# A change to a kernel

A Trainium2 kernel in Tile for eight cores. Each change is traced through the code before it is run; then its result is given, and at the end why.

## The inputs

From the reference program:

~~~python
kernel_name = 'mk_perceiver_d1_seqx_r2_9a9650'
~~~

The reference program's inputs, by name, type and shape, before any split over the cores:

~~~text
x: bfloat16 [16, 64, 512]
ctx_768: bfloat16 [16, 1601, 384]
L0_xattn_ln1_g: bfloat16 [512]
L0_xattn_ln1_b: bfloat16 [512]
L0_xattn_ln2_g: bfloat16 [384]
L0_xattn_ln2_b: bfloat16 [384]
L0_xattn_Wq: bfloat16 [512, 512]
L0_xattn_bq: bfloat16 [512]
L0_xattn_Wk: bfloat16 [384, 512]
L0_xattn_bk: bfloat16 [512]
L0_xattn_Wv: bfloat16 [384, 512]
L0_xattn_bv: bfloat16 [512]
L0_xattn_Wo: bfloat16 [512, 512]
L0_xattn_bo: bfloat16 [512]
L0_attn_Wq: bfloat16 [512, 512]
L0_attn_bq: bfloat16 [512]
L0_attn_Wk: bfloat16 [512, 512]
L0_attn_bk: bfloat16 [512]
L0_attn_Wv: bfloat16 [512, 512]
L0_attn_bv: bfloat16 [512]
L0_attn_Wo: bfloat16 [512, 512]
L0_attn_bo: bfloat16 [512]
L0_attn_rel_emb: bfloat16 [1023, 32]
L0_ffn_W1: bfloat16 [2048, 512]
L0_ffn_b1: bfloat16 [2048]
L0_ffn_W2: bfloat16 [512, 2048]
L0_ffn_b2: bfloat16 [512]
~~~

## The kernel

This version passes the check below.

~~~python
import concourse.bass as bass
import concourse.tile as tile
from concourse import mybir
from concourse.replica_groups import get_dma_mask_from_physical, logical_to_physical_core_id
ACT = mybir.ActivationFunctionType
ALU = mybir.AluOpType
AX = mybir.AxisListType
ENG = mybir.EngineType
BF = mybir.dt.bfloat16
F32 = mybir.dt.float32
CORES = ("core_a", "core_b", "hbm")
GROUP = [list(range(8))]
ORDER = ((0, 0), (1, 0), (0, 1), (1, 1), (2, 0), (3, 0), (2, 1), (3, 1))
def input_shard_spec():
    return {
        "x": (CORES, None, None),
        "ctx_768": (CORES, None, None),
        "L0_ffn_W1": (CORES, None),
        "L0_ffn_W2": (None, CORES),
    }
def kernel(tc, ins, outs):
    nc = tc.nc
    with (
        tc.sbuf_pool(name="sb", bufs=1) as sb,
        tc.psum_pool(name="ps", bufs=1) as ps,
    ):
        with tc.manual_schedule(engines={ENG.PE, ENG.DVE, ENG.Activation, ENG.Pool}):
            fin, fall = _body(tc, nc, ins, sb, ps)
        _gather(tc, nc, outs[0], fin, fall)
def _gather(tc, nc, out, fin, fall):
    n = len(fin)
    rows = out[:, :, :].flatten_outer_dims().rearrange("(r p) d -> p r d", p=128)
    cols = [512 // n * i for i in range(n + 1)]
    with tc.collective(replica_groups=GROUP, shared_outs=[f[:] for f in fall], sems=n) as cc:
        for arm in tc.SwitchCoreId([ENG.Pool], n=128):
            rank = arm.logical % 8
            base = arm.logical - rank
            me, root = int(arm), logical_to_physical_core_id(base, 0)
            for i in range(n):
                if rank:
                    cc.remote_dma(fall[i][:, rank - 1, :], fin[i][:], remote_sem=cc.sems[i], pid=root % 8, routing_id=arm.pa.rid,
                                  dma_engine_mask=get_dma_mask_from_physical(me, root))
            if not rank:
                cc.wait_entry_barrier(synchronizes=[f[:] for f in fall])
            for i in range(n):
                if not rank:
                    got = sum(get_dma_mask_from_physical(logical_to_physical_core_id(base + r, 0), root).bit_count() for r in range(1, 8))
                    cc.wait_inc(cc.sems[i], got, acquire=[fall[i][:]])
    with tc.manual_schedule(engines={ENG.SP}):
      for i in range(n):
        nc.sync.dma_start(out=rows[:, 0, cols[i]:cols[i + 1]], in_=fin[i][:])
        nc.sync.dma_start(out=rows[:, 1:8, cols[i]:cols[i + 1]], in_=fall[i][:])
def _body(tc, nc, ins, sb, ps):
    g = lambda n: ins[n]
    EPS = 1e-5
    dve, act, pool, pe, sp = nc.vector, nc.scalar, nc.gpsimd, nc.tensor, nc.sync
    def sbt(shape, dt, name, **kw):
        return sb.tile(shape, dt, name=name, **kw)
    x_sb = sbt([128, 512], BF, "x_sb")
    sp.dma_start(out=x_sb[:], in_=g("x")[:, :, :].flatten_outer_dims())
    ctx = sbt([128, 2, 13, 384], BF, "ctx")
    cT = sbt([128, 2, 3, 1664], BF, "cT", tag="cT")
    def ctx_load(b, lo, hi):
        sp.dma_start(out=ctx[:, b, lo:hi, :], in_=g("ctx_768")[b, lo * 128:hi * 128, :].rearrange("(t p) d -> p t d", p=128))
    def wload(name, rows):
        k = rows // 128
        t = sbt([128, k, 512], BF, "w_" + name)
        sp.dma_start(out=t[:], in_=g(name)[:, :].rearrange("(k p) n -> p k n", p=128))
        return t
    ctx_load(0, 0, 4)
    ctx_load(1, 0, 4)
    ctx_load(0, 4, 8)
    ctx_load(1, 4, 8)
    wkT = sbt([128, 4, 384], BF, "wkT")
    sp.dma_start_transpose(out=wkT[:], in_=g("L0_xattn_Wk")[:, :])
    wq = wload("L0_xattn_Wq", 512)
    ctx_load(0, 8, 12)
    ctx_load(1, 8, 12)
    for b in range(2):
        sp.dma_start(out=ctx[0:65, b, 12, :], in_=g("ctx_768")[b, 1536:1601, :])
    for b in range(2):
        sp.dma_start_transpose(out=cT[:, b, :, 0:512], in_=g("ctx_768")[b, 0:512, :])
    prA = sbt([8, 128], BF, "prA")
    at = 0
    for n, k in (("L0_xattn_ln1_g", 4), ("L0_xattn_ln1_b", 4)):
        act.dma_start(out=prA[at:at + k, :], in_=g(n)[:].rearrange("(t p) -> t p", p=128))
        at += k
    prG = sbt([3, 128], BF, "prG")
    act.dma_start(out=prG[:], in_=g("L0_xattn_ln2_g")[:].rearrange("(t p) -> t p", p=128))
    bqr = sbt([1, 512], BF, "bqr")
    act.dma_start(out=bqr[:], in_=g("L0_xattn_bq")[:].unsqueeze(0))
    prB = sbt([11, 128], BF, "prB")
    at = 0
    for n, k in (("L0_xattn_ln2_b", 3), ("L0_xattn_bv", 4), ("L0_attn_bv", 4)):
        sp.dma_start(out=prB[at:at + k, :], in_=g(n)[:].rearrange("(t p) -> t p", p=128))
        at += k
    wv = wload("L0_xattn_Wv", 384)
    wo = wload("L0_xattn_Wo", 512)
    w1 = sbt([128, 2, 512], BF, "w1")
    sp.dma_start(out=w1[:], in_=g("L0_ffn_W1")[:, :].rearrange("(t p) d -> p t d", p=128))
    w2 = sbt([128, 4, 256], BF, "w2")
    sp.dma_start(out=w2[:], in_=g("L0_ffn_W2")[:, :].rearrange("(t p) f -> p t f", p=128))
    rel_n = sbt([127, 32], BF, "rel_n")
    sp.dma_start(out=rel_n[:], in_=g("L0_attn_rel_emb")[448:575, :])
    rowt = {}
    for n, k in (("L0_xattn_bo", 512), ("L0_attn_bq", 512), ("L0_attn_bk", 512), ("L0_attn_bo", 512)):
        rowt[n] = sbt([1, k], BF, "row_" + n)
        sp.dma_start(out=rowt[n][:], in_=g(n)[:].unsqueeze(0))
    awq = wload("L0_attn_Wq", 512)
    awk = wload("L0_attn_Wk", 512)
    awv = wload("L0_attn_Wv", 512)
    awo = wload("L0_attn_Wo", 512)
    for n, k in (("L0_ffn_b1", 2048), ("L0_ffn_b2", 512)):
        rowt[n] = sbt([1, k], BF, "row_" + n)
        sp.dma_start(out=rowt[n][:], in_=g(n)[:].unsqueeze(0))
    idb = sbt([128, 128], BF, "idb")
    idf = sbt([128, 128], F32, "idf")
    nidb = sbt([128, 128], BF, "nidb")
    anti = sbt([128, 128], BF, "anti")
    mhalf = sbt([128, 16], F32, "mhalf")
    onesb = sbt([128, 128], BF, "onesb")
    pool.memset(onesb[:], 1.0)
    pool.memset(mhalf[:], -0.5)
    def eye(t, fill, base, pat):
        pool.memset(t[:], 0.0)
        pool.affine_select(out=t[:], in_=t[:], compare_op=ALU.not_equal, fill=fill, base=base, pattern=[[pat, 128]], channel_multiplier=1)
    eye(idb, 1.0, 0, -1)
    negm = sbt([128, 128], BF, "negm")
    pool.memset(negm[:], -1.0 / 384)
    eye(idf, 1.0, 0, -1)
    eye(nidb, -1.0, 0, -1)
    eye(anti, 1.0, -126, 1)
    onesf = sbt([128, 128], F32, "onesf")
    pool.memset(onesf[:], 1.0)
    st = sbt([128, 2, 13, 6], F32, "st")
    pool.memset(st[:, :, 12, :], 1.0)
    qbd = sbt([128, 64, 32], BF, "qbd")
    vd = sbt([128, 2, 16, 33], BF, "vd")
    pool.memset(vd[:, :, :, 32], 1.0)
    def bc(ap, n):
        a = ap.unsqueeze(len(ap.shape))
        return a.to_broadcast(list(ap.shape) + [n])
    def tp_ps(shape, dt=BF):
        return ps.tile(shape, dt, name="tp", tag="tp", bufs=2)
    def mm_ps(shape=(128, 512)):
        return ps.tile(list(shape), F32, name="mm", tag="mm", bufs=2)
    def bank(tag, shape=(128, 512)):
        return ps.tile(list(shape), F32, name="bk" + tag, tag=tag, bufs=1)
    def warm(dst, n):
        for _ in range(n):
            pe.matmul(dst[:, 0:128], lhsT=onesb[:], rhs=onesb[:], start=True, stop=True, skip_group_check=True)
    def flat(t):
        return t[:] if len(t.shape) == 2 else t[:].rearrange("p a b -> p (a b)")
    def ln_stats(src, name, double=False):
        s6 = sbt([128, 6], F32, name + "st")
        mv = sbt([128, 2], F32, name + "mv")
        z = sbt([128, 1], F32, name + "z")
        r = sbt([128, 1], F32, name + "r")
        dve.bn_stats(out=s6[:], in_=src)
        dve.bn_aggr(out=mv[:], in_=s6[:])
        if double:
            dve.tensor_scalar(out=z[:], in0=mv[:, 1:2], scalar1=1.0 + EPS, scalar2=EPS * EPS, op0=ALU.mult, op1=ALU.add)
        else:
            dve.tensor_scalar(out=z[:], in0=mv[:, 1:2], scalar1=EPS, scalar2=None, op0=ALU.add)
        pool.tensor_tensor(out=r[:], in0=z[:], in1=mhalf[:, 0:1], op=ALU.pow)
        return mv, r
    def ln_apply(src, mv, r, name):
        y = sbt([128, 512], BF, name + "y")
        dve.tensor_scalar(out=y[:], in0=src, scalar1=mv[:, 0:1], scalar2=r[:], op0=ALU.subtract, op1=ALU.mult)
        p = tp_ps([128, 4, 128])
        for k in range(4):
            pe.transpose(p[:, k, :], y[:, k * 128:(k + 1) * 128], idb[:])
        return p
    def ln_psum(banks, name, fill, post=lambda: None):
        s6 = sbt([128, 2, 6], F32, name + "st")
        mv = sbt([128, 2], F32, name + "mv")
        z = sbt([128, 1], F32, name + "z")
        r = sbt([128, 1], F32, name + "r")
        y = [sbt([128, 256], BF, name + "y%d" % i) for i in range(2)]
        p = [tp_ps([128, 2, 128], F32) for _ in range(2)]
        fill(p)
        for i in range(2):
            dve.bn_stats(out=s6[:, i, :], in_=banks[i][:])
        dve.bn_aggr(out=mv[:], in_=s6[:])
        dve.tensor_scalar(out=z[:], in0=mv[:, 1:2], scalar1=EPS, scalar2=None, op0=ALU.add)
        pool.tensor_tensor(out=r[:], in0=z[:], in1=mhalf[:, 0:1], op=ALU.pow)
        for i in range(2):
            dve.tensor_scalar(out=y[i][:], in0=banks[i][:], scalar1=mv[:, 0:1], scalar2=None, op0=ALU.subtract)
        dr = sbt([128, 128], BF, name + "dr")
        dve.tensor_scalar(out=dr[:], in0=idb[:], scalar1=r[:], scalar2=None, op0=ALU.mult)
        for i in range(2):
            for m in range(2):
                pe.matmul(p[i][:, m, :], lhsT=y[i][:, m * 128:(m + 1) * 128], rhs=dr[:], start=(m == 0), stop=True, skip_group_check=True)
        yT = sbt([128, 4, 128], BF, name + "yT")
        dve.tensor_copy(yT[:, 0:2, :], p[0][:])
        act.copy(out=yT[:, 2:4, :], in_=p[1][:])
        post()
        full = sbt([128, 512], F32, name + "x")
        for i in range(2):
            act.copy(out=full[:, i * 256:(i + 1) * 256], in_=banks[i][:])
        return full, yT
    def mm_tiles(dst, w, rhs, nk, nm, bias=None, start=True):
        first = start
        if bias is not None:
            for m in range(nm):
                pe.matmul(dst[:, m, :], lhsT=bias[0:1, m * 128:(m + 1) * 128], rhs=onesb[0:1, :], start=first, stop=False, skip_group_check=True)
                first = False
        for m in range(nm):
            for k in range(nk):
                pe.matmul(dst[:, m, :], lhsT=w[:, k, m * 128:(m + 1) * 128], rhs=rhs[:, k, :], start=first, stop=(k == nk - 1), skip_group_check=True)
                first = False
    junk = sbt([128, 384], BF, "junk")
    sm = sbt([128, 2, 13, 2], F32, "sm")
    zc = sbt([128, 2, 13], F32, "zc")
    rc = sbt([128, 2, 13], F32, "rc")
    tmp = sbt([128, 4, 2, 5], F32, "tmp")
    def stats_dve(b, t):
        n = 65 if t == 12 else 128
        dve.bn_stats(out=st[:n, b, t, :], in_=ctx[:n, b, t, :])
    def stats_act(b, t):
        act.activation(out=junk[:], in_=ctx[:, b, t, :], func=ACT.Square, scale=384 ** -0.5, accum_out=sm[:, b, t, 0:1])
        act.activation(out=junk[:], in_=ctx[:, b, t, :], func=ACT.Identity, scale=1.0 / 384, accum_out=sm[:, b, t, 1:2])
    def z_half(eng, bs, lo, hi):
        s = st[:, bs, lo:hi, :]
        a, d = tmp[:, 0, bs, 0:hi - lo], tmp[:, 1, bs, 0:hi - lo]
        eng.tensor_tensor(out=d, in0=s[:, :, :, 1], in1=s[:, :, :, 4], op=ALU.subtract)
        eng.tensor_tensor(out=a, in0=s[:, :, :, 2], in1=s[:, :, :, 5], op=ALU.add)
        eng.tensor_tensor(out=d, in0=d, in1=d, op=ALU.mult)
        eng.tensor_scalar(out=a, in0=a, scalar1=1.0 / 384, scalar2=EPS, op0=ALU.mult, op1=ALU.add)
        eng.tensor_scalar(out=d, in0=d, scalar1=0.25, scalar2=None, op0=ALU.mult)
        eng.tensor_tensor(out=zc[:, bs, lo:hi], in0=a, in1=d, op=ALU.add)
    def z_act(ts, bs):
        m2 = tmp[:, 2, bs, 0:ts.stop - ts.start]
        zz = zc[:, bs, ts]
        pool.tensor_tensor(out=m2, in0=sm[:, bs, ts, 1], in1=sm[:, bs, ts, 1], op=ALU.mult)
        pool.tensor_tensor(out=zz, in0=sm[:, bs, ts, 0], in1=m2, op=ALU.subtract)
        pool.tensor_scalar(out=zz, in0=zz, scalar1=EPS, scalar2=None, op0=ALU.add)
    def rstd(bs, lo, hi):
        nb = bs.stop - bs.start
        pool.tensor_tensor(out=rc[:, bs, lo:hi], in0=zc[:, bs, lo:hi], in1=mhalf[:, 0:nb * (hi - lo)].rearrange("p (b t) -> p b t", b=nb), op=ALU.pow)
    def transposes(b, ts, tag=None):
        p = tp_ps([128, 3, 256]) if tag is None else ps.tile([128, 3, 256], BF, name="tp" + tag, tag=tag, bufs=1)
        w = 0
        for u, t in enumerate(ts):
            n = 65 if t == 12 else 128
            for k in range(3):
                pe.transpose(p[:, k, u * 128:u * 128 + n], ctx[:n, b, t, k * 128:(k + 1) * 128], idb[:n, :n])
            w += n
        o = cT[:, b, :, ts[0] * 128:ts[0] * 128 + w]
        return o, p[:, :, 0:w]
    sS = {}
    def scores_T(lo, hi, nwarm=0):
        w = hi - lo
        p = mm_ps((128, w, 2, 64))
        if nwarm:
            warm(p[:].rearrange("p t b q -> p (t b q)"), nwarm)
        first = True
        for t in range(lo, hi):
            n = 65 if t == 12 else 128
            for b in range(2):
                for k in range(3):
                    pe.matmul(p[:n, t - lo, b, :], lhsT=cT[:, b, k, t * 128:t * 128 + n], rhs=qk[:, k, 64 * b:64 * b + 64],
                              start=first, stop=(k == 2), skip_group_check=True)
                    first = False
        return p
    def scores_r(p, lo, hi):
        n = 65 if lo == 12 else 128
        s = sbt([128, hi - lo, 2, 64], F32, "sS%d" % lo)
        dve.tensor_tensor(out=s[:n], in0=p[:n], in1=bc(rc[:n, :, lo:hi].rearrange("p b t -> p t b"), 64), op=ALU.mult)
        sS[lo] = s
    def scores(lo, hi, tag, nwarm=0):
        w = hi - lo
        n = 65 if lo == 12 else 128
        p = bank(tag)
        warm(p, nwarm)
        for t in range(w):
            pe.transpose(p[:, t * 128:t * 128 + n], sS[lo][:n, t, :, :].rearrange("p b q -> p (b q)"), idf[:n, :n])
        return p[:, 0:(w - 1) * 128 + n]
    def rmax(p, mx):
        dve.tensor_reduce(out=mx, in_=p, axis=AX.X, op=ALU.max)
    B0, B1, BB = slice(0, 1), slice(1, 2), slice(0, 2)
    ev = {}
    def evac(*ids):
        for i in ids:
            act.copy(out=ev[i][0], in_=ev[i][1])
    qp = mm_ps((128, 4, 128))
    warm(flat(qp), 40)
    mv1, r1 = ln_stats(x_sb[:], "l1", double=True)
    stats_act(0, 3)
    stats_dve(0, 0)
    p = ln_apply(x_sb[:], mv1, r1, "l1")
    pool.memset(qbd[:], 0.0)
    pA = tp_ps([128, 8])
    pe.transpose(pA[:], prA[:], idb[0:8, 0:8])
    pcA = sbt([128, 8], F32, "pcA")
    act.copy(out=pcA[:], in_=pA[:])
    x1T = sbt([128, 4, 128], BF, "x1T")
    for k in range(4):
        act.activation(out=x1T[:, k, :], in_=p[:, k, :], func=ACT.Identity, scale=pcA[:, k:k + 1], bias=pcA[:, 4 + k:5 + k])
    warm(flat(qp), 8)
    stats_act(1, 3)
    for t in (1, 2):
        stats_dve(0, t)
    for t in range(3):
        stats_dve(1, t)
    z_half(pool, BB, 0, 3)
    z_act(slice(3, 4), BB)
    rstd(BB, 0, 4)
    ev[0] = transposes(0, (4, 5))
    warm(flat(qp), 4)
    ev[1] = transposes(0, (6, 7))
    ev[2] = transposes(1, (4, 5), "sC")
    ev[3] = transposes(1, (6, 7), "sD")
    warm(flat(qp), 16)
    pG = bank("sA", (128, 3))
    pe.matmul(pG[:], lhsT=prG[:], rhs=idb[0:3, 0:3], start=True, stop=True)
    pcG = sbt([128, 3], F32, "pcG")
    evac(0, 1)
    act.copy(out=pcG[:], in_=pG[:])
    evac(2, 3)
    for t in range(4, 8):
        stats_dve(0, t)
    for t in range(4, 8):
        stats_dve(1, t)
    z_half(pool, BB, 4, 8)
    rstd(BB, 4, 8)
    g2s = sbt([128, 3], F32, "g2s")
    dve.tensor_scalar(out=g2s[:], in0=pcG[:], scalar1=512 ** -0.5, scalar2=None, op0=ALU.mult)
    mm_tiles(qp, wq, x1T, 4, 4, bias=bqr)
    qT = sbt([128, 4, 128], BF, "qT")
    act.copy(out=qT[:], in_=qp[:])
    ev[4] = transposes(0, (8, 9))
    ev[5] = transposes(0, (10, 11))
    kp = mm_ps((128, 3, 128))
    mm_tiles(kp, wkT, qT, 4, 3)
    stats_dve(0, 8)
    stats_dve(0, 9)
    stats_act(0, 10)
    stats_act(0, 11)
    ev[6] = transposes(1, (8, 9), "sC")
    ev[7] = transposes(1, (10, 11), "sD")
    ev[8] = transposes(0, (12,), "sA")
    ev[9] = transposes(1, (12,), "sB")
    stats_dve(0, 12)
    qk0 = sbt([128, 3, 128], BF, "qk0")
    dve.tensor_tensor(out=qk0[:], in0=kp[:], in1=bc(g2s[:], 128), op=ALU.mult)
    stats_dve(1, 12)
    mb = mm_ps((128, 128))
    for k in range(3):
        pe.matmul(mb[:], lhsT=negm[:], rhs=qk0[:, k, :], start=(k == 0), stop=(k == 2))
    mv12 = sbt([128, 2, 2], F32, "mv12")
    for b in range(2):
        dve.bn_aggr(out=mv12[:, b, :], in_=st[:, b, 12, :])
    dve.tensor_scalar(out=zc[:, :, 12], in0=mv12[:, :, 1], scalar1=EPS, scalar2=None, op0=ALU.add)
    z_half(pool, B0, 8, 10)
    z_act(slice(10, 12), B0)
    rstd(B0, 8, 13)
    stats_dve(1, 8)
    qk = sbt([128, 3, 128], BF, "qk")
    dve.tensor_tensor(out=qk[:], in0=qk0[:], in1=mb[:].unsqueeze(1).to_broadcast([128, 3, 128]), op=ALU.add)
    pt1 = scores_T(4, 8, 6)
    stats_act(1, 11)
    evac(4, 5, 6, 7, 8, 9)
    for t in range(9, 11):
        stats_dve(1, t)
    z_act(slice(11, 12), B1)
    z_half(dve, B1, 8, 11)
    rstd(B1, 8, 13)
    scores_r(pt1, 4, 8)
    cmx = sbt([128, 4], F32, "cmx")
    pt0 = scores_T(0, 4)
    scores_r(pt0, 0, 4)
    pt2 = scores_T(8, 12)
    s1 = scores(4, 8, "sA")
    pB = tp_ps([128, 11])
    pe.transpose(pB[:], prB[:], idb[0:11, 0:11])
    pcB = sbt([128, 11], BF, "pcB")
    act.copy(out=pcB[:], in_=pB[:])
    gv = sbt([128, 3, 512], BF, "gv")
    for k in range(3):
        act.mul(out=gv[:, k, :], in_=wv[:, k, :], mul=pcG[:, k:k + 1])
    pt3 = scores_T(12, 13)
    s0 = scores(0, 4, "sB")
    scores_r(pt2, 8, 12)
    rmax(s1, cmx[:, 0:1])
    scores_r(pt3, 12, 13)
    rmax(s0, cmx[:, 1:2])
    nmA = sbt([128, 1], F32, "nmA")
    dve.tensor_scalar(out=nmA[:], in0=cmx[:, 0:1], scalar1=cmx[:, 1:2], scalar2=-1.0, op0=ALU.max, op1=ALU.mult)
    s2 = scores(8, 12, "sC")
    s3 = scores(12, 13, "sD")
    bp = mm_ps((128, 4))
    for m in range(4):
        for k in range(3):
            pe.matmul(bp[:, m:m + 1], lhsT=wv[:, k, m * 128:(m + 1) * 128], rhs=pcB[:, k:k + 1], start=(m == 0 and k == 0), stop=(k == 2), skip_group_check=True)
    wsp = mm_ps((1, 512))
    for k in range(3):
        pe.matmul(wsp[:], lhsT=onesb[:, 0:1], rhs=gv[:, k, :], start=(k == 0), stop=(k == 2))
    rel4 = sbt([127, 4, 32], BF, "rel4")
    pool.tensor_copy(rel4[:], rel_n[:].unsqueeze(1).to_broadcast([127, 4, 32]))
    abvb = sbt([128, 4, 128], BF, "abvb")
    pool.tensor_copy(abvb[:], bc(pcB[:, 7:11], 128))
    P = sbt([128, 13, 128], BF, "P")
    es = sbt([128, 4], F32, "es")
    def exps(p, lo, hi, bias, e):
        W = 65 if lo == 12 else (hi - lo) * 128
        act.activation(out=P[:, lo:hi, :].rearrange("p t j -> p (t j)")[:, 0:W], in_=p, func=ACT.Exp, bias=bias, accum_out=e)
    ab = sbt([128, 2], F32, "ab")
    wj = sbt([128, 1024], BF, "wj")
    exps(s1, 4, 8, nmA[:], es[:, 0:1])
    exps(s0, 0, 4, nmA[:], es[:, 1:2])
    rmax(s2, cmx[:, 2:3])
    rmax(s3, cmx[:, 3:4])
    nm = sbt([128, 1], F32, "nm")
    dve.tensor_reduce(out=nm[:], in_=cmx[:], axis=AX.X, op=ALU.max, negate=True)
    bv1 = sbt([128, 4], F32, "bv1")
    dve.tensor_tensor(out=bv1[:], in0=bp[:], in1=pcB[:, 3:7], op=ALU.add)
    bveff = sbt([128, 4, 128], BF, "bveff")
    pool.tensor_copy(bveff[:], bc(bv1[:], 128))
    alpha = sbt([128, 1], F32, "alpha")
    act.activation(out=alpha[:], in_=nmA[:], func=ACT.Exp, scale=-1.0, bias=nm[:])
    exps(s2, 8, 12, nm[:], es[:, 2:3])
    exps(s3, 12, 13, nm[:], es[:, 3:4])
    nws = sbt([1, 512], BF, "nws")
    act.mul(out=nws[:], in_=wsp[:], mul=-1.0)
    act.activation(out=wj[:], in_=w1[:].rearrange("p a b -> p (a b)"), func=ACT.Abs, accum_out=ab[:, 0:1])
    PT = sbt([128, 13, 2, 64], BF, "PT")
    def p_trans(lo, hi, by=None):
        p = tp_ps([128, hi - lo, 2, 64], F32 if by is not None else BF)
        n = 65 if lo == 12 else 128
        for t in range(lo, hi):
            o = p[:n, t - lo, :, :].rearrange("p b q -> p (b q)")
            if by is None:
                pe.transpose(o, P[:, t, 0:n], idb[:])
            else:
                pe.matmul(o, lhsT=P[:, t, 0:n], rhs=by, start=(t == lo), stop=True, skip_group_check=True)
        dve.tensor_tensor(out=PT[:n, lo:hi], in0=p[:n], in1=bc(rc[:n, :, lo:hi].rearrange("p b t -> p t b"), 64), op=ALU.mult)
    def pv(u, lo, hi, first, last):
        for t in range(lo, hi):
            n = 65 if t == 12 else 128
            for b in range(2):
                for k in range(3):
                    pe.matmul(u[:, k, 64 * b:64 * b + 64], lhsT=ctx[:n, b, t, k * 128:(k + 1) * 128], rhs=PT[:n, t, b, :],
                              start=first, stop=(last and t == hi - 1), skip_group_check=True)
                    first = False
    p_trans(4, 8)
    rp = mm_ps((128, 127))
    pe.matmul(rp[:], lhsT=rel4[:].rearrange("p a b -> p (a b)"), rhs=anti[0:127, 0:127], start=True, stop=True)
    RT = sbt([128, 128], BF, "RT")
    act.copy(out=RT[:, 0:127], in_=rp[:])
    p_trans(0, 4)
    uA = bank("sA", (128, 3, 128))
    pv(uA, 4, 8, True, False)
    rs = sbt([128, 1], F32, "rs")
    es2 = sbt([128, 2], F32, "es2")
    dve.tensor_tensor(out=es2[:], in0=es[:, 0:4:2], in1=es[:, 1:4:2], op=ALU.add)
    dve.scalar_tensor_tensor(out=rs[:], in0=es2[:, 0:1], scalar=alpha[:], in1=es2[:, 1:2], op0=ALU.mult, op1=ALU.add)
    dve.reciprocal(out=rs[:], in_=rs[:])
    drs = sbt([128, 128], BF, "drs")
    dve.tensor_scalar(out=drs[:], in0=idb[:], scalar1=rs[:], scalar2=None, op0=ALU.mult)
    dal = sbt([128, 128], BF, "dal")
    dve.tensor_scalar(out=dal[:], in0=idb[:], scalar1=rs[:], scalar2=alpha[:], op0=ALU.mult, op1=ALU.mult)
    pv(uA, 0, 4, False, True)
    p_trans(8, 12, drs[:])
    p_trans(12, 13, drs[:])
    ap_ = mm_ps((128, 128))
    pe.matmul(ap_[:], lhsT=onesb[:], rhs=dal[:], start=True, stop=True)
    alb = sbt([128, 128], F32, "alb")
    act.copy(out=alb[:], in_=ap_[:])
    act.activation(out=wj[:], in_=w2[:].rearrange("p a b -> p (a b)"), func=ACT.Abs, accum_out=ab[:, 1:2])
    x2p = [bank("sC", (128, 256)), bank("sD", (128, 256))]
    for i in range(2):
        cs = slice(256 * i, 256 * i + 256)
        for m in range(4):
            pe.matmul(x2p[i][:], lhsT=bveff[:, m, :], rhs=wo[:, m, cs], start=(m == 0), stop=False, skip_group_check=True)
    uB = bank("sB", (128, 3, 128))
    pv(uB, 8, 10, True, False)
    spm = mm_ps((128, 2))
    pe.matmul(spm[0:1, :], lhsT=onesf[:, 0:1], rhs=ab[:], start=True, stop=True)
    mine = sbt([1, 2], F32, "mine")
    act.copy(out=mine[:], in_=spm[0:1, :])
    every = sbt([1, 8, 2], F32, "every")
    with tc.collective(replica_groups=GROUP, shared_outs=[every[:]], sems=1) as cc:
        (recv,) = cc.sems
        inc = cc.remote_dma_broadcast_einops(every[:], mine[:], remote_sem=recv, repeat="R p f -> S p R f")
        cc.wait_inc(recv, inc, acquire=[every[:]])
    pv(uB, 10, 13, False, True)
    uAs = sbt([128, 3, 128], F32, "uAs")
    dve.tensor_tensor(out=uAs[:], in0=uA[:], in1=alb[:].unsqueeze(1).to_broadcast([128, 3, 128]), op=ALU.mult)
    uT = sbt([128, 3, 128], BF, "uT")
    dve.tensor_tensor(out=uT[:], in0=uB[:], in1=uAs[:], op=ALU.add)
    up = mm_ps((1, 128))
    for k in range(3):
        pe.matmul(up[:], lhsT=onesb[:, 0:1], rhs=uT[:, k, :], start=(k == 0), stop=(k == 2))
    ub = sbt([1, 128], BF, "ub")
    act.mul(out=ub[:], in_=up[:], mul=1.0 / 384)
    vps = [mm_ps((128, 2, 128)), bank("sA", (128, 2, 128))]
    vTs = [sbt([128, 2, 128], BF, "vT%d" % i) for i in range(2)]
    def v_half(i):
        for m in range(2):
            for k in range(3):
                pe.matmul(vps[i][:, m, :], lhsT=gv[:, k, (2 * i + m) * 128:(2 * i + m + 1) * 128], rhs=uT[:, k, :], start=(m == 0 and k == 0), stop=False, skip_group_check=True)
    v_half(0)
    th = sbt([128, 2, 2], F32, "th")
    tall = [None, None]
    masks = {}
    def tern_masks(i, w):
        A, B = w.shape[1], w.shape[2]
        pos = sbt([128, A, B], BF, "pos%d" % i)
        neg = sbt([128, A, B], BF, "neg%d" % i)
        dve.tensor_scalar(out=pos[:], in0=w[:], scalar1=th[:, 0, i:i + 1], scalar2=None, op0=ALU.is_gt)
        dve.tensor_scalar(out=neg[:], in0=w[:], scalar1=th[:, 1, i:i + 1], scalar2=None, op0=ALU.is_lt)
        masks[i] = pos, neg
    tws = [sbt([128, 1024], BF, "tw%d" % i) for i in range(2)]
    def tern_T(i, w, half, late=False):
        A = w.shape[1]
        pos, neg = masks[i]
        p = mm_ps()
        for s in range(4):
            q = half * 4 + s
            j, a = q // A, q % A
            for u, (t, idn) in enumerate(((pos, idb), (neg, nidb))):
                pe.matmul(p[:, s * 128:(s + 1) * 128], lhsT=t[:, a, j * 128:(j + 1) * 128], rhs=idn[:],
                          start=(s == 0 and u == 0), stop=(u == 1), skip_group_check=True)
        last_tw = lambda: act.copy(out=tws[i][:, half * 512:(half + 1) * 512], in_=p[:])
        if late:
            return last_tw
        last_tw()
    def tern_send(i):
        ta = sbt([128, 8, 1024], BF, "tall%d" % i)
        with tc.collective(replica_groups=GROUP, shared_outs=[ta[:]], sems=1) as cc:
            (recv,) = cc.sems
            inc = cc.remote_dma_broadcast_einops(ta[:], tws[i][:], remote_sem=recv, repeat="R p f -> S p R f")
            cc.wait_inc(recv, inc, acquire=[ta[:]])
        tall[i] = ta
    tot = sbt([1, 2], F32, "tot")
    dve.tensor_reduce(out=tot[:], in_=every[:].rearrange("p r f -> p f r"), axis=AX.X, op=ALU.add)
    dve.tensor_scalar(out=tot[:], in0=tot[:], scalar1=1.0 / (2048 * 512), scalar2=1e-8, op0=ALU.mult, op1=ALU.max)
    hp = tp_ps([128, 2], F32)
    pe.matmul(hp[:], lhsT=onesf[0:1, :], rhs=tot[:], start=True, stop=True)
    dve.tensor_scalar(out=th[:, 0, :], in0=hp[:], scalar1=0.5, scalar2=None, op0=ALU.mult)
    dve.tensor_scalar(out=th[:, 1, :], in0=hp[:], scalar1=-0.5, scalar2=None, op0=ALU.mult)
    tern_masks(0, w1)
    v_half(1)
    for i in range(2):
        for m in range(2):
            pe.matmul(vps[i][:, m, :], lhsT=nws[0:1, (2 * i + m) * 128:(2 * i + m + 1) * 128], rhs=ub[:], start=False, stop=True, skip_group_check=True)
    for i in range(2):
        cs = slice(256 * i, 256 * i + 256)
        pe.matmul(x2p[i][:], lhsT=idb[:], rhs=x_sb[:, cs], start=False, stop=False, skip_group_check=True)
        pe.matmul(x2p[i][:], lhsT=onesb[0:1, :], rhs=rowt["L0_xattn_bo"][:, cs], start=False, stop=False, skip_group_check=True)
    warm(bank("sB"), 1)
    dve.tensor_copy(vTs[0][:], vps[0][:])
    tern_masks(1, w2)
    act.copy(out=vTs[1][:], in_=vps[1][:])
    for m, i in ORDER:
        pe.matmul(x2p[i][:], lhsT=vTs[m // 2][:, m % 2, :], rhs=wo[:, m, 256 * i:256 * i + 256], start=False, stop=(m == 3), skip_group_check=True)
    falls = [sbt([128, 7, 256], BF, "fall%d" % i) for i in range(2)]
    for f in falls:
        pool.memset(f[:], 0.0)
    held = []
    def fill2(p):
        tern_T(0, w1, 0)
        tern_T(0, w1, 1)
        tern_T(1, w2, 0)
        held.append(tern_T(1, w2, 1, True))
    x2, yT = ln_psum(x2p, "l2", fill2, lambda: held[0]())
    tern_send(0)
    tern_send(1)
    qpA = mm_ps((128, 2, 128))
    qpB = mm_ps((128, 2, 128))
    kp = bank("sA", (128, 4, 128))
    for m in range(4):
        pe.matmul(kp[:, m, :], lhsT=rowt["L0_attn_bk"][0:1, m * 128:(m + 1) * 128], rhs=onesb[0:1, :], start=(m == 0), stop=False, skip_group_check=True)
    for i, qq in enumerate((qpA, qpB)):
        for m in range(2):
            pe.matmul(qq[:, m, :], lhsT=rowt["L0_attn_bq"][0:1, (2 * i + m) * 128:(2 * i + m + 1) * 128], rhs=onesb[0:1, :], start=(m == 0), stop=False, skip_group_check=True)
        for m in range(2):
            for k in range(4):
                pe.matmul(qq[:, m, :], lhsT=awq[:, k, (2 * i + m) * 128:(2 * i + m + 1) * 128], rhs=yT[:, k, :], start=False, stop=(k == 3), skip_group_check=True)
    for m in range(4):
        for k in range(4):
            pe.matmul(kp[:, m, :], lhsT=awk[:, k, m * 128:(m + 1) * 128], rhs=yT[:, k, :], start=False, stop=(k == 3), skip_group_check=True)
    for hh in range(4):
        sl = slice(32 * hh, 32 * hh + 32)
        for i, qq in enumerate((qpA, qpB)):
            o = qbd[sl, :, hh * 8 + 4 * i:hh * 8 + 4 * i + 4].rearrange("p i c -> p c i")
            i_ = qq[sl, :, :].rearrange("p t (b i) -> p (t b) i", b=2)
            if i:
                act.copy(out=o, in_=i_)
            else:
                dve.tensor_copy(o, i_)
    kT = sbt([128, 4, 128], BF, "kT")
    act.mul(out=kT[:], in_=kp[:], mul=32 ** -0.5)
    vp = tp_ps([128, 512], F32)
    for k in range(4):
        pe.matmul(vp[:], lhsT=yT[:, k, :], rhs=awv[:, k, :], start=(k == 0), stop=(k == 3))
    for b in range(2):
        mine_ = slice(64 * b, 64 * b + 64)
        act.copy(out=vd[mine_, b, :, 0:32], in_=vp[mine_, :].rearrange("p (h d) -> p h d", h=16))
    CTp = [bank("sC"), bank("sD")]
    X = [bank("sA"), bank("sB")]
    CT = sbt([128, 1024], F32, "CT")
    for il in range(2):
        first = [True, True]
        for ht in range(4):
            for b in range(2):
                for half in range(2):
                    i0 = half * 32 + il * 16
                    bh = ht * 2 + b
                    pe.matmul(
                        CTp[il][64 * half:64 * half + 64, :].rearrange("p (i g c) -> p i g c", i=16, g=4)[:, :, :, bh],
                        lhsT=kT[:, ht, b * 64:(b + 1) * 64],
                        rhs=qbd[:, i0:i0 + 16, :].rearrange("p i (g c) -> p i g c", g=4)[:, :, :, bh],
                        start=first[half], stop=True, skip_group_check=True)
                    first[half] = False
        dve.tensor_scalar(out=CT[:, il * 512:(il + 1) * 512], in0=CTp[il][:], scalar1=100000.0, scalar2=-100000.0, op0=ALU.min, op1=ALU.max)
    started = set()
    order = sorted(range(64), key=lambda i: ((i % 32) // 16, i))
    Pa = sbt([128, 2, 8, 64], BF, "Pa")
    PaT = sbt([128, 8, 128], BF, "PaT")
    amx = sbt([128, 2, 8], BF, "amx")
    XV = [X[k][:].rearrange("p (t j) -> p t j", j=64) for k in range(2)]
    for k in range(2):
        for i in order[32 * k:32 * k + 32]:
            t1, half = (i % 32) // 4, i // 32
            bk, qd = t1 // 4, i % 4
            c0 = (t1 % 4) * 128 + half * 64
            pe.matmul(X[bk][32 * qd:32 * qd + 32, c0:c0 + 64], lhsT=qbd[:, i, :], rhs=RT[:, 63 - i:127 - i],
                      start=(bk, qd) not in started, stop=True, skip_group_check=True, tile_position=(0, 32 * qd))
            started.add((bk, qd))
        for t1 in range(4 * k, 4 * k + 4):
            pe.matmul(X[k][:, (t1 % 4) * 128:(t1 % 4 + 1) * 128], lhsT=CT[:, t1 * 128:(t1 + 1) * 128], rhs=idf[:],
                      start=False, stop=True, skip_group_check=True, is_transpose=True)
    x3p = [mm_ps((128, 256)) for _ in range(2)]
    def x3_bias(i):
        cs = slice(256 * i, 256 * i + 256)
        pe.matmul(x3p[i][:], lhsT=onesb[0:1, :], rhs=rowt["L0_attn_bo"][:, cs], start=True, stop=False, skip_group_check=True)
        for m in range(4):
            pe.matmul(x3p[i][:], lhsT=abvb[:, m, :], rhs=awo[:, m, cs], start=False, stop=False, skip_group_check=True)
    def x3_res(i):
        pe.matmul(x3p[i][:], lhsT=idf[:], rhs=x2[:, 256 * i:256 * i + 256], start=False, stop=False, skip_group_check=True)
    for k in range(2):
        with nc.allow_low_precision(reason="row max rounded to bf16"):
            dve.tensor_reduce(out=amx[:, k, :], in_=XV[k], axis=AX.X, op=ALU.max, negate=True)
        pe.matmul(XV[k], lhsT=idb[:], rhs=bc(amx[:, k, :], 64), start=False, stop=True, skip_group_check=True)
        act.activation(out=Pa[:, k, :, :], in_=XV[k], func=ACT.Exp)
        if k == 0:
            x3_bias(0)
    for b in range(2):
        dve.tensor_copy(vd[64 - 64 * b:128 - 64 * b, b, :, :], vd[64 * b:64 * b + 64, b, :, :])
    for k in range(2):
        p = tp_ps([128, 4, 128])
        for t in range(4):
            pe.transpose(p[:, t, :], Pa[:, k, 2 * t:2 * t + 2, :].rearrange("p a j -> p (a j)"), idb[:])
        dve.tensor_copy(PaT[:, 4 * k:4 * k + 4, :], p[:])
        if k == 0:
            x3_bias(1)
    x3_res(0)
    cp = [bank("sC", (128, 8, 33)), bank("sD", (128, 8, 33))]
    cn = [sbt([128, 256], BF, "cn%d" % i) for i in range(2)]
    srec = sbt([128, 2, 8], F32, "srec")
    cxT = [sbt([128, 2, 128], BF, "cxT%d" % i) for i in range(2)]
    for gq in range(2):
        seen = set()
        for h in range(8 * gq, 8 * gq + 8):
            ht, hh = h // 4, h % 4
            for b in range(2):
                for half in range(2):
                    qd = 2 * b + half
                    pe.matmul(cp[gq][32 * qd:32 * qd + 32, h % 8, :],
                              lhsT=PaT[64 * half:64 * half + 64, :, :].rearrange("p t (i c) -> p t i c", c=32)[:, :, :, hh * 8 + ht * 2 + b],
                              rhs=vd[64 * half:64 * half + 64, b, h, :],
                              start=qd not in seen, stop=True, skip_group_check=True, tile_position=(64 * half, 32 * qd))
                    seen.add(qd)
        dve.reciprocal(out=srec[:, gq, :], in_=cp[gq][:, :, 32])
        dve.scalar_tensor_tensor(out=cn[gq][:].rearrange("p (h d) -> p h d", h=8), in0=cp[gq][:, :, 0:32],
                                 scalar=1.0 / (1.0 + 1e-8), in1=bc(srec[:, gq, :], 32), op0=ALU.mult, op1=ALU.mult)
    x3_res(1)
    for i in range(2):
        p = tp_ps([128, 2, 128])
        for m in range(2):
            pe.transpose(p[:, m, :], cn[i][:, m * 128:(m + 1) * 128], idb[:])
        if i == 0:
            act.copy(out=cxT[i][:], in_=p[:])
        else:
            dve.tensor_copy(cxT[i][:], p[:])
    gj = sbt([1, 2], F32, "gj")
    act.activation(out=gj[:], in_=tot[:], func=ACT.Gelu)
    for m, i in ORDER:
        pe.matmul(x3p[i][:], lhsT=cxT[m // 2][:, m % 2, :], rhs=awo[:, m, 256 * i:256 * i + 256], start=False, stop=(m == 3), skip_group_check=True)
    hps = [bank("s" + t, (128, 4, 128)) for t in "ABCD"]
    def fill3(p):
        warm(flat(p[0]), 16)
        for q in range(4):
            for s in range(4):
                ft = q * 4 + s
                pe.matmul(hps[q][:, s, :], lhsT=rowt["L0_ffn_b1"][0:1, ft * 128:(ft + 1) * 128], rhs=onesb[0:1, :], start=(s == 0), stop=False, skip_group_check=True)
    x3, zT = ln_psum(x3p, "l3", fill3)
    fps = [mm_ps((128, 256)) for _ in range(2)]
    for c in range(2):
        pe.matmul(fps[c][:], lhsT=onesb[0:1, :], rhs=rowt["L0_ffn_b2"][:, c * 256:c * 256 + 256], start=True, stop=False, skip_group_check=True)
    hT = sbt([128, 16, 128], BF, "hT", tag="cT")
    for q in range(4):
        for s in range(4):
            ft = q * 4 + s
            for k in range(4):
                pe.matmul(hps[q][:, s, :], lhsT=tall[0][:, ft // 2, :].rearrange("p (k s f) -> p k s f", k=4, s=2)[:, k, ft % 2, :],
                          rhs=zT[:, k, :], start=False, stop=(k == 3), skip_group_check=True)
        act.activation(out=hT[:, q * 4:q * 4 + 4, :], in_=hps[q][:], func=ACT.Gelu)
    fin = []
    for c in range(2):
        cs = slice(c * 256, c * 256 + 256)
        for ft in range(16):
            o = (ft % 2) * 512 + c * 256
            pe.matmul(fps[c][:], lhsT=hT[:, ft, :], rhs=tall[1][:, ft // 2, o:o + 256], start=False, stop=(ft == 15), skip_group_check=True)
        fin.append(sbt([128, 256], BF, "fin%d" % c))
        dve.tensor_tensor(out=fin[c][:], in0=fps[c][:], in1=x3[:, cs], op=ALU.add)
    return fin, falls
~~~

## The check

Each version is built for the chip and then run in the instruction-level simulator with its race detector on. The run must end, and the outputs must be finite and agree with the reference within bounds. A version can fail by a data race, a semaphore race, a deadlock, NaN or inf, wrong values, a read of memory that it has not written, or a refusal by the build. The simulator fills memory that was never written with NaN and refuses most reads of bytes that still belong to an earlier tile. Tile gives a tile its slot at its first write; tiles of one tag take their slots in the order in which the code first writes them, while other ready work may be reordered; a deadlock over slots is found when the kernel is built.

## Change 1, to the kernel above

~~~diff
--- before.py
+++ after.py
@@ -103,16 +103,19 @@
     rel_n = sbt([127, 32], BF, "rel_n")
     sp.dma_start(out=rel_n[:], in_=g("L0_attn_rel_emb")[448:575, :])
     rowt = {}
-    for n, k in (("L0_xattn_bo", 512), ("L0_attn_bq", 512), ("L0_attn_bk", 512), ("L0_attn_bo", 512)):
+    for n, k in (("L0_xattn_bo", 512), ("L0_attn_bq", 512), ("L0_attn_bk", 512)):
         rowt[n] = sbt([1, k], BF, "row_" + n)
         sp.dma_start(out=rowt[n][:], in_=g(n)[:].unsqueeze(0))
     awq = wload("L0_attn_Wq", 512)
     awk = wload("L0_attn_Wk", 512)
     awv = wload("L0_attn_Wv", 512)
     awo = wload("L0_attn_Wo", 512)
-    for n, k in (("L0_ffn_b1", 2048), ("L0_ffn_b2", 512)):
-        rowt[n] = sbt([1, k], BF, "row_" + n)
-        sp.dma_start(out=rowt[n][:], in_=g(n)[:].unsqueeze(0))
+    rowt["L0_ffn_b1"] = sbt([1, 2048], BF, "row_b1")
+    sp.dma_start(out=rowt["L0_ffn_b1"][:], in_=g("L0_ffn_b1")[:].unsqueeze(0))
+    wide = {}
+    for n in ("L0_attn_bo", "L0_ffn_b2"):
+        wide[n] = sbt([128, 512], BF, "wide_" + n)
+        sp.dma_start(out=wide[n][:], in_=g(n)[:].unsqueeze(0).to_broadcast([128, 512]))
     idb = sbt([128, 128], BF, "idb")
     idf = sbt([128, 128], F32, "idf")
     nidb = sbt([128, 128], BF, "nidb")
@@ -171,7 +174,7 @@
         for k in range(4):
             pe.transpose(p[:, k, :], y[:, k * 128:(k + 1) * 128], idb[:])
         return p
-    def ln_psum(banks, name, fill, post=lambda: None):
+    def ln_psum(banks, name, fill):
         s6 = sbt([128, 2, 6], F32, name + "st")
         mv = sbt([128, 2], F32, name + "mv")
         z = sbt([128, 1], F32, name + "z")
@@ -194,7 +197,6 @@
         yT = sbt([128, 4, 128], BF, name + "yT")
         dve.tensor_copy(yT[:, 0:2, :], p[0][:])
         act.copy(out=yT[:, 2:4, :], in_=p[1][:])
-        post()
         full = sbt([128, 512], F32, name + "x")
         for i in range(2):
             act.copy(out=full[:, i * 256:(i + 1) * 256], in_=banks[i][:])
@@ -324,6 +326,8 @@
         stats_dve(1, t)
     z_half(pool, BB, 4, 8)
     rstd(BB, 4, 8)
+    g2m = sbt([128, 3, 128], BF, "g2m")
+    pool.tensor_scalar(out=g2m[:], in0=bc(pcG[:], 128), scalar1=-1.0 / 384, scalar2=None, op0=ALU.mult)
     g2s = sbt([128, 3], F32, "g2s")
     dve.tensor_scalar(out=g2s[:], in0=pcG[:], scalar1=512 ** -0.5, scalar2=None, op0=ALU.mult)
     mm_tiles(qp, wq, x1T, 4, 4, bias=bqr)
@@ -376,9 +380,6 @@
     pe.transpose(pB[:], prB[:], idb[0:11, 0:11])
     pcB = sbt([128, 11], BF, "pcB")
     act.copy(out=pcB[:], in_=pB[:])
-    gv = sbt([128, 3, 512], BF, "gv")
-    for k in range(3):
-        act.mul(out=gv[:, k, :], in_=wv[:, k, :], mul=pcG[:, k:k + 1])
     pt3 = scores_T(12, 13)
     s0 = scores(0, 4, "sB")
     scores_r(pt2, 8, 12)
@@ -393,9 +394,9 @@
     for m in range(4):
         for k in range(3):
             pe.matmul(bp[:, m:m + 1], lhsT=wv[:, k, m * 128:(m + 1) * 128], rhs=pcB[:, k:k + 1], start=(m == 0 and k == 0), stop=(k == 2), skip_group_check=True)
-    wsp = mm_ps((1, 512))
+    wsp = mm_ps()
     for k in range(3):
-        pe.matmul(wsp[:], lhsT=onesb[:, 0:1], rhs=gv[:, k, :], start=(k == 0), stop=(k == 2))
+        pe.matmul(wsp[:], lhsT=g2m[:, k, :], rhs=wv[:, k, :], start=(k == 0), stop=(k == 2))
     rel4 = sbt([127, 4, 32], BF, "rel4")
     pool.tensor_copy(rel4[:], rel_n[:].unsqueeze(1).to_broadcast([127, 4, 32]))
     abvb = sbt([128, 4, 128], BF, "abvb")
@@ -421,8 +422,11 @@
     act.activation(out=alpha[:], in_=nmA[:], func=ACT.Exp, scale=-1.0, bias=nm[:])
     exps(s2, 8, 12, nm[:], es[:, 2:3])
     exps(s3, 12, 13, nm[:], es[:, 3:4])
-    nws = sbt([1, 512], BF, "nws")
-    act.mul(out=nws[:], in_=wsp[:], mul=-1.0)
+    wm = sbt([128, 512], BF, "wm")
+    act.copy(out=wm[:], in_=wsp[:])
+    gv = sbt([128, 3, 512], BF, "gv")
+    for k in range(3):
+        pool.scalar_tensor_tensor(out=gv[:, k, :], in0=wv[:, k, :], scalar=pcG[:, k:k + 1], in1=wm[:], op0=ALU.mult, op1=ALU.add)
     act.activation(out=wj[:], in_=w1[:].rearrange("p a b -> p (a b)"), func=ACT.Abs, accum_out=ab[:, 0:1])
     PT = sbt([128, 13, 2, 64], BF, "PT")
     def p_trans(lo, hi, by=None):
@@ -489,17 +493,16 @@
     dve.tensor_tensor(out=uAs[:], in0=uA[:], in1=alb[:].unsqueeze(1).to_broadcast([128, 3, 128]), op=ALU.mult)
     uT = sbt([128, 3, 128], BF, "uT")
     dve.tensor_tensor(out=uT[:], in0=uB[:], in1=uAs[:], op=ALU.add)
-    up = mm_ps((1, 128))
-    for k in range(3):
-        pe.matmul(up[:], lhsT=onesb[:, 0:1], rhs=uT[:, k, :], start=(k == 0), stop=(k == 2))
-    ub = sbt([1, 128], BF, "ub")
-    act.mul(out=ub[:], in_=up[:], mul=1.0 / 384)
+    for i in range(2):
+        pe.matmul(x2p[i][:], lhsT=idb[:], rhs=x_sb[:, 256 * i:256 * i + 256], start=False, stop=False, skip_group_check=True)
+    for i in range(2):
+        pe.matmul(x2p[i][:], lhsT=onesb[0:1, :], rhs=rowt["L0_xattn_bo"][:, 256 * i:256 * i + 256], start=False, stop=False, skip_group_check=True)
     vps = [mm_ps((128, 2, 128)), bank("sA", (128, 2, 128))]
     vTs = [sbt([128, 2, 128], BF, "vT%d" % i) for i in range(2)]
     def v_half(i):
         for m in range(2):
             for k in range(3):
-                pe.matmul(vps[i][:, m, :], lhsT=gv[:, k, (2 * i + m) * 128:(2 * i + m + 1) * 128], rhs=uT[:, k, :], start=(m == 0 and k == 0), stop=False, skip_group_check=True)
+                pe.matmul(vps[i][:, m, :], lhsT=gv[:, k, (2 * i + m) * 128:(2 * i + m + 1) * 128], rhs=uT[:, k, :], start=(m == 0 and k == 0), stop=(k == 2), skip_group_check=True)
     v_half(0)
     th = sbt([128, 2, 2], F32, "th")
     tall = [None, None]
@@ -512,7 +515,7 @@
         dve.tensor_scalar(out=neg[:], in0=w[:], scalar1=th[:, 1, i:i + 1], scalar2=None, op0=ALU.is_lt)
         masks[i] = pos, neg
     tws = [sbt([128, 1024], BF, "tw%d" % i) for i in range(2)]
-    def tern_T(i, w, half, late=False):
+    def tern_T(i, w, half):
         A = w.shape[1]
         pos, neg = masks[i]
         p = mm_ps()
@@ -522,10 +525,7 @@
             for u, (t, idn) in enumerate(((pos, idb), (neg, nidb))):
                 pe.matmul(p[:, s * 128:(s + 1) * 128], lhsT=t[:, a, j * 128:(j + 1) * 128], rhs=idn[:],
                           start=(s == 0 and u == 0), stop=(u == 1), skip_group_check=True)
-        last_tw = lambda: act.copy(out=tws[i][:, half * 512:(half + 1) * 512], in_=p[:])
-        if late:
-            return last_tw
-        last_tw()
+        act.copy(out=tws[i][:, half * 512:(half + 1) * 512], in_=p[:])
     def tern_send(i):
         ta = sbt([128, 8, 1024], BF, "tall%d" % i)
         with tc.collective(replica_groups=GROUP, shared_outs=[ta[:]], sems=1) as cc:
@@ -542,14 +542,6 @@
     dve.tensor_scalar(out=th[:, 1, :], in0=hp[:], scalar1=-0.5, scalar2=None, op0=ALU.mult)
     tern_masks(0, w1)
     v_half(1)
-    for i in range(2):
-        for m in range(2):
-            pe.matmul(vps[i][:, m, :], lhsT=nws[0:1, (2 * i + m) * 128:(2 * i + m + 1) * 128], rhs=ub[:], start=False, stop=True, skip_group_check=True)
-    for i in range(2):
-        cs = slice(256 * i, 256 * i + 256)
-        pe.matmul(x2p[i][:], lhsT=idb[:], rhs=x_sb[:, cs], start=False, stop=False, skip_group_check=True)
-        pe.matmul(x2p[i][:], lhsT=onesb[0:1, :], rhs=rowt["L0_xattn_bo"][:, cs], start=False, stop=False, skip_group_check=True)
-    warm(bank("sB"), 1)
     dve.tensor_copy(vTs[0][:], vps[0][:])
     tern_masks(1, w2)
     act.copy(out=vTs[1][:], in_=vps[1][:])
@@ -558,20 +550,18 @@
     falls = [sbt([128, 7, 256], BF, "fall%d" % i) for i in range(2)]
     for f in falls:
         pool.memset(f[:], 0.0)
-    held = []
+    kp = bank("sA", (128, 4, 128))
     def fill2(p):
         tern_T(0, w1, 0)
         tern_T(0, w1, 1)
         tern_T(1, w2, 0)
-        held.append(tern_T(1, w2, 1, True))
-    x2, yT = ln_psum(x2p, "l2", fill2, lambda: held[0]())
+        for m in range(4):
+            pe.matmul(kp[:, m, :], lhsT=rowt["L0_attn_bk"][0:1, m * 128:(m + 1) * 128], rhs=onesb[0:1, :], start=(m == 0), stop=False, skip_group_check=True)
+    x2, yT = ln_psum(x2p, "l2", fill2)
     tern_send(0)
-    tern_send(1)
+    pool.tensor_tensor(out=x2[:], in0=x2[:], in1=wide["L0_attn_bo"][:], op=ALU.add)
     qpA = mm_ps((128, 2, 128))
     qpB = mm_ps((128, 2, 128))
-    kp = bank("sA", (128, 4, 128))
-    for m in range(4):
-        pe.matmul(kp[:, m, :], lhsT=rowt["L0_attn_bk"][0:1, m * 128:(m + 1) * 128], rhs=onesb[0:1, :], start=(m == 0), stop=False, skip_group_check=True)
     for i, qq in enumerate((qpA, qpB)):
         for m in range(2):
             pe.matmul(qq[:, m, :], lhsT=rowt["L0_attn_bq"][0:1, (2 * i + m) * 128:(2 * i + m + 1) * 128], rhs=onesb[0:1, :], start=(m == 0), stop=False, skip_group_check=True)
@@ -615,6 +605,8 @@
                         start=first[half], stop=True, skip_group_check=True)
                     first[half] = False
         dve.tensor_scalar(out=CT[:, il * 512:(il + 1) * 512], in0=CTp[il][:], scalar1=100000.0, scalar2=-100000.0, op0=ALU.min, op1=ALU.max)
+    tern_T(1, w2, 1)
+    tern_send(1)
     started = set()
     order = sorted(range(64), key=lambda i: ((i % 32) // 16, i))
     Pa = sbt([128, 2, 8, 64], BF, "Pa")
@@ -635,9 +627,8 @@
     x3p = [mm_ps((128, 256)) for _ in range(2)]
     def x3_bias(i):
         cs = slice(256 * i, 256 * i + 256)
-        pe.matmul(x3p[i][:], lhsT=onesb[0:1, :], rhs=rowt["L0_attn_bo"][:, cs], start=True, stop=False, skip_group_check=True)
         for m in range(4):
-            pe.matmul(x3p[i][:], lhsT=abvb[:, m, :], rhs=awo[:, m, cs], start=False, stop=False, skip_group_check=True)
+            pe.matmul(x3p[i][:], lhsT=abvb[:, m, :], rhs=awo[:, m, cs], start=(m == 0), stop=False, skip_group_check=True)
     def x3_res(i):
         pe.matmul(x3p[i][:], lhsT=idf[:], rhs=x2[:, 256 * i:256 * i + 256], start=False, stop=False, skip_group_check=True)
     for k in range(2):
@@ -691,15 +682,14 @@
         pe.matmul(x3p[i][:], lhsT=cxT[m // 2][:, m % 2, :], rhs=awo[:, m, 256 * i:256 * i + 256], start=False, stop=(m == 3), skip_group_check=True)
     hps = [bank("s" + t, (128, 4, 128)) for t in "ABCD"]
     def fill3(p):
-        warm(flat(p[0]), 16)
+        warm(flat(p[0]), 12)
         for q in range(4):
             for s in range(4):
                 ft = q * 4 + s
                 pe.matmul(hps[q][:, s, :], lhsT=rowt["L0_ffn_b1"][0:1, ft * 128:(ft + 1) * 128], rhs=onesb[0:1, :], start=(s == 0), stop=False, skip_group_check=True)
     x3, zT = ln_psum(x3p, "l3", fill3)
+    pool.tensor_tensor(out=x3[:], in0=x3[:], in1=wide["L0_ffn_b2"][:], op=ALU.add)
     fps = [mm_ps((128, 256)) for _ in range(2)]
-    for c in range(2):
-        pe.matmul(fps[c][:], lhsT=onesb[0:1, :], rhs=rowt["L0_ffn_b2"][:, c * 256:c * 256 + 256], start=True, stop=False, skip_group_check=True)
     hT = sbt([128, 16, 128], BF, "hT", tag="cT")
     for q in range(4):
         for s in range(4):
@@ -713,7 +703,7 @@
         cs = slice(c * 256, c * 256 + 256)
         for ft in range(16):
             o = (ft % 2) * 512 + c * 256
-            pe.matmul(fps[c][:], lhsT=hT[:, ft, :], rhs=tall[1][:, ft // 2, o:o + 256], start=False, stop=(ft == 15), skip_group_check=True)
+            pe.matmul(fps[c][:], lhsT=hT[:, ft, :], rhs=tall[1][:, ft // 2, o:o + 256], start=(ft == 0), stop=(ft == 15), skip_group_check=True)
         fin.append(sbt([128, 256], BF, "fin%d" % c))
         dve.tensor_tensor(out=fin[c][:], in0=fps[c][:], in1=x3[:, cs], op=ALU.add)
     return fin, falls
~~~

### Trace

1. The hunks in order.
 - Loads: `L0_attn_bo` and `L0_ffn_b2` become [128,512] tiles in `wide`; `L0_ffn_b1` keeps its row under tile name `row_b1`.
 - `ln_psum` loses `post`.
 - New Pool tile `g2m` [128,3,128].
 - The Activation `gv` loop is removed; `wsp` grows from (1,512) to (128,512), tag mm.
 - `nws` becomes `wm` [128,512]; `gv` is built on Pool.
 - `up`/`ub` are removed; the residual and `L0_xattn_bo` matmuls into `x2p` (sC, sD) move up.
 - `v_half` gets `stop=(k == 2)`; `tern_T` loses `late`.
 - The `nws` matmuls and `warm(bank("sB"), 1)` go.
 - `kp` (sA) and its bias move into `fill2`; Pool adds `wide` to `x2`.
 - `tern_T(1, w2, 1)` and `tern_send(1)` move after the `CT` clamps.
 - The `x3_bias` row matmul goes; `fill3` warms 12; Pool adds b2 to `x3`; `fps` starts at `ft == 0`.

2. Who fills each `wide` tile, and does any old reader remain? `to_broadcast([128, 512])` repeats a [1,512] DRAM row over 128 partitions, as a source. The DMA page of the Trainium skill allows a source to repeat elements; the destination names each once. All 128×512 elements are written. The old reads `rowt["L0_attn_bo"]` and `rowt["L0_ffn_b2"]` are both deleted. `rowt["L0_ffn_b1"]` is still set under the key `fill3` uses, and `rowt` still holds xattn_bo, bq and bk. Names agree.

3. Is `g2m` legal and ready? Its input is `pcG`, an SBUF fp32 tile written by `act.copy(out=pcG[:], in_=pG[:])` before it in program order. Pool touches no PSUM. `bc(pcG[:], 128)` has shape [128,3,128], equal to the output. The PE reader is the `wsp` loop, much later. The Pool instructions directly in front are `z_half` and `rstd`, waiting only on earlier DVE work.

4. Does the new algebra equal the old? Old: v[n] = Σ_c gv[c,n]u[c] − (Σ_c gv[c,n])·(Σ_c u[c])/384, with gv = g·wv. New: `wsp[m,n]` = Σ over k=0,1,2 and p of (−g/384)·wv, the same for each of 128 rows m. Hence wm[n] = −Σ_c gv[c,n]/384 on every partition, and `gv` = wv·g + wm. Then Σ_c (g·wv + wm)u equals the old expression. The divisor appears once, and the sign is in `g2m`. Rounding changes only at bf16 size.

5. Can Pool execute the new `gv` line? Operands: `wv[:, k, :]` bf16 [128,512], scalar `pcG[:, k:k + 1]` [128,1] fp32, `wm[:]` bf16 SBUF. PSUM is avoided because Activation evacuates `wsp` first. The Trainium skill does not list this opcode for GpSimd, nor forbid it; shapes and memories are consistent. `gv` is written in three trips, 0, 1, 2, before `v_half(0)`; the former earlier use, in `wsp`, now reads `wv`. This is the residual build risk.

6. Do the mm slots cycle? There are two. From `bp`: bp slot 0, wsp 1, rp 0, ap_ 1, spm 0, vps[0] 1, tern(0,0) 0, tern(0,1) 1, tern(1,0) 0, qpA 1, qpB 0, tern(1,1) 1, x3p[0] 0, x3p[1] 1, fps[0] 0, fps[1] 1 (relative labels). rp waits for the DVE read making `bv1`; ap_ for `act.copy(out=wm[:], in_=wsp[:])`; spm for `RT`; vps[0] for `alb`; tern(0,0) for `mine`; tern(0,1) for the `vTs[0]` copy. tern(1,0) waits for the first tern copy. qpA and qpB wait for tern copies inside `fill2`. tern(1,1) waits for the DVE and Activation `qbd` copies of qpA; x3p[0] for those of qpB; x3p[1] for the last tern copy. Every freeing read precedes its claimant in the written order, so the four ordered engines cannot form a cycle here.

7. The single banks. sA goes uA, vps[1], kp, X[0], hps. `kp` is first written in `fill2`, after `act.copy(out=vTs[1][:], in_=vps[1][:])`. Its m=0 matmul starts, m=1..3 overwrite on clear bits, and the awk matmuls add; no other tile uses sA between. Does removing the sB warm leave X[1] unwritten? The X loop still starts each (bank, quadrant) pair once through `started`. uB is already read by `uT`. Nothing depended on that bank's contents.

8. Do the moved `x2p` matmuls accumulate correctly? Both banks were opened by the `bveff` loop with `start=(m == 0)`. The identity and bias additions have start False, and `ORDER` finishes with m=3. No start falls between. For `vps`, m=0,k=0 clears the full bank; m=1,k=0 finds clear bits and overwrites; k=1,2 add. `stop` changes no bits: the PSUM page of the Trainium skill states that last_mm has no observable effect.

9. Removed starters: `x3_bias(0)` and `x3_bias(1)` now start at m=0, before `x3_res` and `ORDER`. `fps[c]` starts at ft=0, adds ft=1 through 15. Both targets get an opening matmul over all 256 columns.

10. Are the biases counted once? `x2` is written by two Activation copies, then Pool adds bo to all 512 columns. The only readers of x2 are the two `x3_res` calls, later; bo thus enters x3p once. `x3` receives b2 after `ln_psum` returns, so `zT` is unaffected, and the final DVE add reads x3 afterwards. In-place Pool adds use identical input and output ranges; the same core serves the same partitions. Tile orders the cross-engine accesses.

11. Does the delayed send lose a half or stall the cores? `tws[1]` columns 0..511 are copied in `fill2`, 512..1023 after the `CT` loop; `tern_send(1)` follows. `tws[0]` has both halves before `tern_send(0)`. Suppose the receive wait holds Pool: each core sends before its own wait, and the producers of the second send (PE, DVE, Activation) need nothing from the later Pool stream. Pool's x2 add precedes that send, needing only the copies and a load. All cores run the same order, each collective has its own `cc.sems`, and increments are not shared.

12. Space and leftovers: wide tiles replace rows of 1024 bytes per partition each, equal reservations. `g2m` adds 768, `wm` replaces `nws` at 1024, `ub` leaves 256: growth about 512 bytes, too small to matter. `held`, `post`, `nws`, `ub`, `up` have no remaining readers.

13. Weighing: no ordering, written-bit or slot fault follows. The riskiest access is the new Pool `gv` instruction feeding both `v_half` calls; the line `act.copy(out=wm[:], in_=wsp[:])` gives it an SBUF operand written over all 128 rows. The forecast is a pass, with a build refusal of that operation as the main doubt.

Verdict before the run: it passes the check (chance of passing: 80 in 100).

### Result

The version was refused by the build.

~~~text
ValueError: I-654: Engine Pool is invalid for TensorScalarPtr instruction. Must be DVE. A scalar_tensor_tensor runs only on the Vector engine (DVE), and the compiler refuses the program. Use nc.vector.scalar_tensor_tensor
~~~

## Trying a fix

Step 5 named this line as the build risk: message I-654 refuses Pool for TensorScalarPtr, the form of the `pool.scalar_tensor_tensor` that builds `gv`. DVE must run it. No other printed Pool call has this opcode, and one instruction keeps the single rounding of `gv`.

~~~diff
--- before.py
+++ after.py
@@ -427,5 +427,5 @@
     gv = sbt([128, 3, 512], BF, "gv")
     for k in range(3):
-        pool.scalar_tensor_tensor(out=gv[:, k, :], in0=wv[:, k, :], scalar=pcG[:, k:k + 1], in1=wm[:], op0=ALU.mult, op1=ALU.add)
+        dve.scalar_tensor_tensor(out=gv[:, k, :], in0=wv[:, k, :], scalar=pcG[:, k:k + 1], in1=wm[:], op0=ALU.mult, op1=ALU.add)
     act.activation(out=wj[:], in_=w1[:].rearrange("p a b -> p (a b)"), func=ACT.Abs, accum_out=ab[:, 0:1])
     PT = sbt([128, 13, 2, 64], BF, "PT")
~~~

DVE already runs this operation for `rs`, and all operands start at partition 0 in SBUF. In its new queue it waits for `wm`, whose Activation and PE producers need only DVE work written before it, such as `nm` and `bv1`, so no cycle arises. Tile sizes and written bits stay the same. The remaining risk is a second fault that the refusal hid, in the `wide` loads, `g2m` or the moved send; a pass is more likely. Chance of passing: 86 in 100.

The patched version passed the check.

The pass confirms that the engine of the one `gv` line was the whole refusal, and that no second fault lay behind it for the check; the patched version was not run on a chip. The try's example `bv1` is not a producer that `wm` needs: `bv1` reads `bp`, while `wsp` takes the slot that `scores_r(pt3, 12, 13)` frees. The DVE work that `wm` waits behind is that read and `nm`, both written before the new `gv` lines, so the conclusion that no cycle arises stands. The patch cures the fault for the check. It gives up Pool as the builder of `gv`: three instructions now stand in the DVE queue, though Activation stays relieved of them and the new algebra is kept.

## Why change 1 failed

The deciding rule comes from the builder's message: this opcode belongs to one engine, and shapes, dtypes and memories do not enter into it. Before the change Activation built `gv` with `act.mul`, and the kernel's two `scalar_tensor_tensor` calls, for `rs` and `cn`, were both issued by `dve`.

On a chip. The build refuses this version, so no program exists and nothing reaches a chip.

The trace in hindsight. Step 5 went wrong. It reached the exact line and asked the right question, but let "shapes and memories are consistent" stand for permission. Step 13 kept "a build refusal of that operation as the main doubt" and still forecast a pass.

The printed code held a warning, not a proof: Pool's compute instructions in the passing kernel are only `memset`, `affine_select`, `tensor_copy`, `tensor_tensor` and `tensor_scalar`. This was a new opcode for that engine.

Step 6 misnames the readers of two tiles: in the `qbd` loop `dve.tensor_copy` alone reads qpA and `act.copy` alone reads qpB, so tern(1,1) waits for DVE copies only and x3p[0] for Activation copies only; its slot order stands. Step 11's supposition that the receive wait itself holds Pool is false: by default `cc.wait_inc` executes nothing, and later accesses to the acquired buffer wait. Neither touches the refusal, and the patched version passed with both parts of the code unchanged.

To carry over. When a change moves arithmetic to Pool, check each opcode that Pool has not issued before: `scalar_tensor_tensor` is built for the Vector engine only, and legal operands do not make the instruction legal.
